# A change to a kernel

A Trainium2 kernel in raw Bass. Each change is traced through the code before it is run; then its result is given, and at the end why.

## The inputs

From the reference program:

~~~python
kernel_name = 'mk_hybrid_d1_jaxref_r8_26ca5f'
~~~

The reference program's inputs, by name, type and shape:

~~~text
L0_attn_a_x: float32 [16, 256, 128]
L0_attn_a_log_A_real: float32 [128, 64]
L0_attn_a_A_imag: float32 [128, 64]
L0_attn_a_C_re: float32 [128, 64]
L0_attn_a_C_im: float32 [128, 64]
L0_attn_a_log_dt: float32 [128]
L0_attn_a_D: float32 [128]
L0_attn_a_ln_w: float32 [128]
L0_attn_a_ln_b: float32 [128]
L0_attn_b_Wqkv: float32 [128, 384]
L0_attn_b_Wout: float32 [128, 128]
L0_ffn_gate_w: float32 [128, 8]
L0_ffn_gate_b: float32 [8]
L0_ffn_w1: float32 [8, 128, 512]
L0_ffn_b1: float32 [8, 512]
L0_ffn_w2: float32 [8, 512, 128]
L0_ffn_b2: float32 [8, 128]
L0_ffn_ws1: float32 [128, 512]
L0_ffn_bs1: float32 [512]
L0_ffn_ws2: float32 [512, 128]
L0_ffn_bs2: float32 [128]
~~~

## The kernel

This version passes the check below. Parts that the changes do not touch are left out, as marked.

~~~python
from contextlib import ExitStack
import numpy as np
import concourse.bass as bass
from concourse import mybir
ALU = mybir.AluOpType
ACT = mybir.ActivationFunctionType
AX = mybir.AxisListType
F32 = mybir.dt.float32
F16 = mybir.dt.float16
BF16 = mybir.dt.bfloat16
I32 = mybir.dt.int32
P = 128
D = 128
NB, SEQ = 16, 256
NT = NB * SEQ // P
TPB = SEQ // P
BANK = 512
# ... lines 18 to 28 left out
NE, HID = 8, 512
NX = NE + 1
MT = HID // P
GT = BANK // P
NG = NT // GT
WS = 1024.0
UN = 8
TS = 2 * P
# ... lines 37 to 39 left out
GRP = 8
NGRP = NT // GRP
ROUTED_IN_ATTENTION = NGRP - 1
STRIDE = NT * P + TS
# ... lines 44 to 46 left out
GH, HG = 4, 4
# ... lines 48 to 51 left out
CT = 8
# ... lines 53 to 88 left out
def front_stage(nc, t):
    with ExitStack() as ctx:
# ... lines 91 to 93 left out
        def carve(*shape):
            n = int(np.prod(shape))
            v = scratch[:, at[0]:at[0] + n]
            at[0] += n
            if len(shape) == 2:
                v = v.rearrange("p (a b) -> p a b", b=shape[1])
            if len(shape) == 3:
                v = v.rearrange("p (a b c) -> p a b c", b=shape[1], c=shape[2])
            return v
# ... lines 103 to 130 left out
        ps = t.psum
# ... lines 132 to 158 left out
        up_mm, hidden, split, down_mm, merged, high, primed = (sem(n) for n in (
            "up_mm", "hidden", "split", "down_mm", "merged", "high", "primed"))
# ... lines 161 to 165 left out
        route = route_program(nc, t, sem, scratch[:, early_at + rows_words:])
# ... lines 167 to 175 left out
        def _(sp):
# ... lines 177 to 206 left out
            for r in regs:
                row = sp.snap(r, min_val=0, max_val=NE * STRIDE - TS)
# ... lines 209 to 214 left out
        def _(pool):
# ... lines 216 to 298 left out
        def _(act):
# ... lines 300 to 330 left out
            def normalise(g):
                act.wait_ge(x_nmr, g + 1)
                for i in range(GRP * g, GRP * g + GRP):
                    ins = nc.scalar.activation(XN[:, i, :], t.RES[:, i, :], ACT.Identity,
                                               bias=m_n.nmr[:, i:i + 1], scale=m_n.rstd[:, i:i + 1])
                ins.then_inc(xn_ready, 1)
# ... lines 337 to 347 left out
            def normal(g):
# ... lines 349 to 355 left out
                nc.scalar.activation(t.ROWS[:, s, 0:D], XN[:, s, :], ACT.Copy).then_inc(row_high, 1)
            def gelu(g):
                act.wait_ge(split, g + 1)
# ... lines 359 to 363 left out
                nc.scalar.activation(H16[:, g % 2, 0], HF[:, g % 2], ACT.Copy).then_inc(high, 1)
# ... lines 365 to 368 left out
            for q in range(4):
                act.wait_ge(kdig_mm, q + 1)
                nc.scalar.activation(KDIG[0:LF, :, 32 * q:32 * q + 32],
                                     ps[4 + q][0:LF, :].rearrange("a (h b) -> a b h", b=LF),
                                     ACT.Copy, scale=2.0).then_inc(kdig_sb, 1)
            normalise(1)
            act.wait_ge(klag_mm, 1)
            nc.scalar.activation(KLAG, ps[5][:, 0:SEQ].rearrange("p (t h) -> p t h", h=D), ACT.Copy).then_inc(klag_sb, 1)
# ... lines 377 to 383 left out
            for k in range(2):
                act.wait_ge(halves_mm, k + 1)
                nc.scalar.activation(t.XT[:, k, 0:GRP * P], ps[k].bitcast(F16), ACT.Copy).then_inc(halves, 1)
# ... lines 387 to 400 left out
        def _(pe):
# ... lines 402 to 427 left out
            def down(g):
                pe.wait_ge(split, g + 3)
                pe.wait_ge(merged, g + 1)
                for j in range(GT):
                    out = ps[4 + g % 2][:, D * j:D * j + D]
                    for m in range(MT):
                        js = slice(P * j, P * j + P)
# ... lines 435 to 439 left out
            def gate(g):
                if g == 0:
                    pe.wait_ge(halves, 2)
                else:
                    pe.wait_ge(turned[g], 16 * GRP)
                    route.logits_taken(pe, g - 1)
                    route.ranks_taken(pe, g - 1)
                route.gate(pe, g, ps[7])
# ... lines 448 to 504 left out
        def _(dve):
# ... lines 506 to 600 left out
            dve.sem_inc(split, 2)
# ... lines 602 to 633 left out
            def statistics(g):
                for tt in range(TPB):
                    dve.wait_ge(inv_mm, 2 * g + tt + 1)
                    for b in range(CB):
                        ins = dve.bn_stats(t.STATS[:, 4 * tt + b, :], CONV[2 * g + tt][:, D * b:D * b + D])
                link(ins)
                mg = rows_of(t.NRM, NT + 8 * g, NT + 8 * g + 8)
                norm_statistics(dve, link, t.STATS[:, 0:8, :], mg).then_inc(r_var, 1)
            def offsets(g):
                mg = rows_of(t.NRM, NT + 8 * g, NT + 8 * g + 8)
                dve.wait_ge(r_rstd, g + 1)
                stt(mg.nmr, mg.mean, -1.0, mg.rstd, ALU.mult, ALU.mult).then_inc(r_nmr, 1)
# ... lines 646 to 681 left out
            def split_step(g):
                dve.wait_ge(down_mm, g + 1)
                dve.wait_ge(high, g + 1)
                tt_(H16[:, g % 2, 1], HF[:, g % 2], H16[:, g % 2, 0], ALU.subtract).then_inc(split, 1)
# ... lines 686 to 744 left out
def tile_list(t, dve, link, E8, LISTS, ends_set, listed):
# ... lines 746 to 750 left out
    last = t.BASE[0:1, NGRP, :]
    link(tt(COUNT, last, t.BASE[0:1, 0, :], ALU.subtract))
    dve.tensor_copy(t.ENDS, last).then_inc(ends_set, 1)
# ... lines 754 to 772 left out
def route_program(nc, t, sem, scratch):
# ... lines 774 to 797 left out
    def gate(pe, g, bank):
        for j in range(GRP):
            s = slice(P * (GRP * g + j), P * (GRP * g + j + 1))
            for k, (x, w) in enumerate(((t.XTH, t.GWH), (t.XTL, t.GWH), (t.XTH, t.GWL))):
                ins = pe.matmul(bank[:, NE * j:NE * j + NE], x[:, s], w, start=(k == 0), stop=(k == 2))
        ins.then_inc(gate_mm, 1)
    def logits_taken(pe, g):
        pe.wait_ge(logits_read, g - part.first + 1)
    def rank(pe, g, bank):
        pe.wait_ge(zeroed, 1)
        pe.wait_ge(chosen_set, g - part.first + 1)
        pe.matmul(bank[:, 0:n + NE], t.BEFORE, CHOSEN.rearrange("p t e -> p (t e)"), start=True, stop=False, skip_group_check=True)
        for j in range(GRP):
            ins = pe.matmul(bank[:, NE * (j + 1):n + NE], t.ONES16,
                            CHOSEN[:, j:j + 1, :].broadcast_to([P, GRP - j, NE]),
                            start=False, stop=(j == GRP - 1), skip_group_check=True)
        ins.then_inc(rank_mm, 1)
# ... lines 815 to 830 left out
    def second(dve, g):
# ... lines 832 to 840 left out
    def positions(dve, g, bank):
# ... lines 842 to 845 left out
        dve.tensor_tensor(t.BASE[:, g + 1, :], bank[:, n:n + NE], base, ALU.add).then_inc(ranks_read, 1)
# ... lines 847 to 851 left out
    def dispatch_first(pool, g, tiles=range(GRP)):
        done = g - part.first
        pool.wait_ge(placed, done + 1)
        pool.wait_ge(iotas, 1 + 2 * done)
        for i in range(GRP * g + tiles.start, GRP * g + tiles.stop):
            nc.gpsimd.indirect_dma_start(xs, bass.IndirectOffsetOnAxis(ap=t.PLACE[:, 0, i:i + 1], axis=0),
                                         ROWI[:, i, :], None).then_inc(sent[i % GRP // (GRP // 2)], 16)
    def dispatch_second(pool, g, halves=range(2)):
# ... lines 860 to 872 left out
    def sent_all(pool, last):
        for h in range(2):
            pool.wait_ge(sent[h], 16 * GRP * (last - part.first))
    part.first = 0
    part.clear, part.gate, part.logits_taken, part.rank, part.ranks_taken = clear, gate, logits_taken, rank, ranks_taken
    part.largest, part.second, part.chosen = largest, second, chosen
    part.logits, part.select, part.positions, part.place = logits, select, positions, place
    part.dispatch, part.sent_all = dispatch, sent_all
    part.dispatch_first, part.dispatch_second = dispatch_first, dispatch_second
    return part
def batch_norm_program(nc, t, sem, route, first):
# ... lines 884 to 917 left out
    def turn(sp, c):
        sp.wait_ge(rows_set, c - first + 1)
        if c - first >= 4:
            landed(sp, c - 4)
        for i in range(TPB * c, TPB * c + TPB):
            sp.dma_start_transpose(t.XT[:, :, P * i:P * i + P], t.ROWS[:, i, 0:2 * D]).then_inc(turned[(c - first) % 4], 16)
    def landed(eng, c):
        eng.wait_ge(turned[(c - first) % 4], 16 * TPB * ((c - first) // 4 + 1))
    part.gpsimd, part.scalar, part.turn, part.landed = gpsimd, scalar, turn, landed
    return part
def shared_stage(nc, t, tag, first):
    with ExitStack() as ctx:
        sem = stage_semaphores(nc, ctx, f"x{tag}_")
        up_mm, hidden, split, down_mm, merged, high, primed = (sem(n) for n in (
# ... lines 932 to 944 left out
        route = route_program(nc, t, sem, at[:, 6 * NE + SLOTS * (NE + 2):])
        route.first = first
# ... lines 947 to 951 left out
        def _(sp):
# ... lines 953 to 959 left out
            for r in regs:
                row = sp.snap(r, min_val=0, max_val=NE * STRIDE - TS)
# ... lines 962 to 966 left out
        def _(pool):
# ... lines 968 to 977 left out
        def _(pe):
# ... lines 979 to 985 left out
            def down(g):
                pe.wait_ge(split, g + 3)
                pe.wait_ge(merged, g + 1)
                for j in range(GT):
                    out = t.psum[4 + g % 2][:, D * j:D * j + D]
                    for m in range(MT):
                        js = slice(P * j, P * j + P)
# ... lines 993 to 1001 left out
            def gate(g):
                pe.wait_ge(turned[g - first], 16 * len(fresh[g - first]))
                if g > first:
                    route.logits_taken(pe, g - 1)
                route.gate(pe, g, t.psum[6])
            def rank(g):
                if g > first:
                    route.ranks_taken(pe, g - 1)
                route.rank(pe, g, t.psum[7])
# ... lines 1011 to 1018 left out
        def _(act):
            def normal(f, tiles):
# ... lines 1021 to 1027 left out
                nc.scalar.activation(t.ROWS[:, s, 0:D], t.XN[:, s, :], ACT.Copy).then_inc(row_high, 1)
# ... lines 1029 to 1033 left out
            for g in range(NG):
                act.wait_ge(split, g + 1)
# ... lines 1036 to 1040 left out
        def _(dve):
# ... lines 1042 to 1047 left out
            dve.sem_inc(split, 2)
# ... lines 1049 to 1064 left out
            def split_step(g):
# ... lines 1066 to 1069 left out
                dve.tensor_tensor(H16[:, g % 2, 1], HF[:, g % 2], H16[:, g % 2, 0], ALU.subtract).then_inc(split, 1)
# ... lines 1071 to 1093 left out
def routed_program(nc, t, tag, sem, back_at):
# ... lines 1095 to 1115 left out
    BACK = [carve(F32, 2, CT, D) for _ in range(NT // CT)]
# ... lines 1117 to 1120 left out
    up_mm, hidden, high, split, down_mm, y_set = (sem(n) for n in (
        "up_mm", "hidden", "high", "split", "down_mm", "y_set"))
    back_in, primed = [sem(f"back_in{i}") for i in range(NT // CT)], sem("primed")
    ps = t.psum
# ... lines 1125 to 1127 left out
    def after(eng, s, n):
        if not (isinstance(n, int) and n <= 0):
            eng.wait_ge(s, n)
# ... lines 1131 to 1172 left out
    def tensor(pe):
# ... lines 1174 to 1195 left out
        def body(k, first, last):
            mine = expert_values(pe, k, 0)
            late = expert_values(pe, k, 1)
# ... lines 1199 to 1220 left out
    def vector(dve):
        def take_out(k, i, e):
            n = k * UN + i
            after(dve, down_mm, n + 1)
            after(dve, y_out[i % 4], written(k, i) - 16 * NHALF)
            dve.tensor_tensor(Y[i % 4], ps[6 + i % 2][:, 0:NHALF * D].rearrange("p (h d) -> p h d", d=D),
                              t.B2[:, e, :].rearrange("p (o d) -> p o d", o=1).broadcast_to([P, NHALF, D]), ALU.add).then_inc(y_set, 1)
        def fetch_bias(i, e):
            dve.tensor_copy(BIAS[i % 4], t.B1[:, e, :]).then_inc(bias_set, 1)
        def body(k, first, last):
            ahead = expert_values(dve, k, 2)
            late = expert_values(dve, k, 1)
# ... lines 1233 to 1237 left out
            for i in range(tiles_of(last)):
# ... lines 1239 to 1243 left out
                dve.tensor_tensor(H16[i % 4][:, 1], HF[i % 2], H16[i % 4][:, 0], ALU.subtract).then_inc(split, 1)
# ... lines 1245 to 1264 left out
        ins = dve.scalar_tensor_tensor(res, routed.BACK[c][:, 0, i % CT], t.WEIGHT[:, 0, i:i + 1], res, ALU.mult, ALU.add)
    return ins
def weigh_second(nc, t, routed, c, tiles):
    for i in tiles:
        row = routed.BACK[c][:, 1, i % CT]
        ins = nc.scalar.activation(row, row, ACT.Copy, scale=t.WEIGHT[:, 1, i:i + 1])
    return ins
def last_stage(nc, t, store):
    with ExitStack() as ctx:
# ... lines 1274 to 1280 left out
        def _(sp):
# ... lines 1282 to 1287 left out
        def _(pool):
            routed.gpsimd(pool)
        @block.tensor
        def _(pe):
            routed.tensor(pe)
        @block.scalar
        def _(act):
# ... lines 1295 to 1300 left out
        def _(dve):
# ... lines 1302 to 1311 left out
def middle_program(nc, t, sem, routed):
    first_added, second_weighted, summed = sem("d_first_added"), sem("d_second_weighted"), sem("d_summed")
    link_step, stats_in, rooted, nmr = sem("d_link"), sem("d_stats"), sem("d_rooted"), sem("d_nmr")
    xn_act, xn_dve, turned, high, low = sem("d_xn_act"), sem("d_xn_dve"), sem("d_turned"), sem("d_high"), sem("d_low")
    part = Bag()
    part.low = low
# ... lines 1318 to 1326 left out
    def second(k):
# ... lines 1328 to 1335 left out
    def weigh(act, k):
        act.wait_ge(routed.back_in[chunk(k)], 32)
        weigh_second(nc, t, routed, chunk(k), tiles(k)).then_inc(second_weighted, 1)
    def first(dve, k):
        dve.wait_ge(routed.back_in[chunk(k)], 32)
        weigh_first(dve, t, routed, chunk(k), tiles(k)).then_inc(first_added, 1)
    def add(dve, k):
        dve.wait_ge(first_added, k + 1)
        dve.wait_ge(second_weighted, k + 1)
        dve.tensor_tensor(t.RES[:, rows(k), :], t.RES[:, rows(k), :], second(k), ALU.add).then_inc(summed, 1)
    def statistics(dve, k):
        dve.wait_ge(summed, k + 1)
        for i in tiles(k):
            ins = dve.bn_stats(t.RSTATS[:, i, :], t.RES[:, i, :])
        link_dve(dve, ins)
        norm_statistics(dve, lambda x: link_dve(dve, x), t.RSTATS[:, rows(k), :], numbers(k)).then_inc(stats_in, 1)
# ... lines 1352 to 1355 left out
    def offsets(dve, k):
        m = numbers(k)
        dve.wait_ge(rooted, k + 1)
        dve.scalar_tensor_tensor(m.nmr, m.mean, -1.0, m.rstd, ALU.mult, ALU.mult).then_inc(nmr, 1)
    def normal_dve(dve, k):
        m, first = numbers(k), PIECES[k][0]
# ... lines 1362 to 1367 left out
        m, first = numbers(k), PIECES[k][0]
# ... lines 1369 to 1373 left out
    def bank(q):
        return t.psum[4 + q] if q < 4 else t.psum[1]
    def turn(pe, q):
# ... lines 1377 to 1380 left out
        if q > 4:
            pe.wait_ge(low, q)
# ... lines 1383 to 1385 left out
    def highs(act, q):
        act.wait_ge(turned, q + 1)
        nc.scalar.activation(t.XTH[:, BANK * q:BANK * (q + 1)], bank(q), ACT.Copy).then_inc(high, 1)
    def lows(dve, q):
        dve.wait_ge(high, q + 1)
        s = slice(BANK * q, BANK * (q + 1))
        dve.tensor_tensor(t.XTL[:, s], bank(q), t.XTH[:, s], ALU.subtract).then_inc(low, 1)
    part.weigh, part.first, part.add, part.statistics, part.root = weigh, first, add, statistics, root
    part.offsets, part.normal_dve, part.normal = offsets, normal_dve, normal
    part.turn, part.highs, part.lows = turn, highs, lows
    return part
def attention_stage(nc, t):
    with ExitStack() as ctx:
        sem = stage_semaphores(nc, ctx, "a_")
        routed = routed_program(nc, t, "f", sem, ARENA - BACK_WORDS)
        middle = middle_program(nc, t, sem, routed)
# ... lines 1402 to 1412 left out
        KST = [carve(F16, HG, SEQ) for _ in range(3)]
        DENSE = [carve(F16, 4, SEQ) for _ in range(2)]
        PR = [carve(F32, 3, BANK) for _ in range(2)]
# ... lines 1416 to 1427 stand in the diff
        XH = t.XTH.rearrange("p (b n) -> p b n", n=SEQ)
# ... lines 1429 to 1434 stand in the diff
            "proj", "v_mm", "highs_set", "parts", "vset", "m_mm", "m_red", "m16", "mt_mm", "mrow_set"))
        dense_out, qk_in = [sem(f"dense_out{i}") for i in range(2)], [sem(f"qk_in{i}") for i in range(3)]
        mrow_in = [sem(f"mrow_in{h}") for h in range(2)]
        (st_mm, exps, av_mm, ot_set, ft_mm, att, fa_mm, att_hi, att_lo, fo_mm, added) = (sem(n) for n in (
            "st_mm", "exps", "av_mm", "ot_set", "ft_mm", "att", "fa_mm", "att_hi", "att_lo", "fo_mm", "added"))
        block = ctx.enter_context(nc.Block())
        def after(eng, s, n):
            if not (isinstance(n, int) and n <= 0):
                eng.wait_ge(s, n)
        assert at[0] + ROUTE_WORDS <= ARENA - BACK_WORDS
# ... lines 1445 to 1456 stand in the diff
        def _(sp):
            for r in range(3):
                sp.dma_start(t.dram["spread"][r][:, 3], t.dram["fixed_rows"]).then_inc(consts_in, 16)
            routed.sync(sp)
            sp.wait_ge(consts_in, 48)
# ... lines 1462 to 1486 stand in the diff
                    load_qk(b + 2)
            body(-2, 0, STAGES[-2])
            pipeline(sp, body)
            for c in range(NB - 5, NB - 1):
                batches.landed(sp, c)
        @block.gpsimd
        def _(pool):
            words = [v.rearrange("p G g n -> p (G g n)").bitcast(F32) for v in QPAD]
            for v in (*words, V32[0], V32[1], IDB, MASKB, MASKT):
# ... lines 1496 to 1499 left out
            nc.gpsimd.affine_select(out=IDB, in_=IDB, compare_op=ALU.not_equal, fill=1.0, base=0,
                                    pattern=[[-1, P]], channel_multiplier=1).then_inc(masks, 1)
            nc.gpsimd.affine_select(out=MASKB, in_=MASKB, compare_op=ALU.is_ge, fill=-1.0e30, base=0,
                                    pattern=[[0, GH], [-1, P]], channel_multiplier=1).then_inc(masks, 1)
            nc.gpsimd.affine_select(out=MASKT, in_=MASKT, compare_op=ALU.is_ge, fill=-1.0e30, base=0,
                                    pattern=[[0, GH], [1, P]], channel_multiplier=-1).then_inc(masks, 1)
            routed.gpsimd(pool)
            for k in range(len(PIECES)):
                middle.root(pool, k)
            route.clear(pool)
# ... lines 1510 to 1519 stand in the diff
            def project(c):
                if c < TPB:
                    pe.wait_ge(middle.low, 1)
                for k in range(2):
                    out, ws = ps[0][:, SEQ * k:SEQ * k + SEQ], slice(D * k, D * k + D)
                    for i, (w, x) in enumerate(((t.QKWH, XH), (t.QKWH, XL), (t.QKWL, XH))):
                        ins = pe.matmul(out, w[:, ws], x[:, c, :], start=(i == 0), stop=(i == 2))
                ins.then_inc(proj, 1)
            def values(c):
                for tile in range(TPB):
                    js = slice(P * tile, P * tile + P)
# ... lines 1531 to 1563 stand in the diff
                    after(pe, mrow_in[G // 2], 64 * b + 64)
                if b == 0 and G == 0:
                    pe.wait_ge(middle.low, 4)
                after(pe, exps, 4 * b + G)
# ... lines 1568 to 1577 stand in the diff
                    after(pe, vset, b + 1)
                if G % 2 == 0:
                    after(pe, ot_set, 2 * b - 1 + G // 2)
                half = ps[4][:, SEQ * (G % 2):SEQ * (G % 2) + SEQ]
                for g in range(GH):
                    out = half[32 * g:32 * g + 32, :]
                    early = PR[G % 2][:, g // 2, SEQ * (g % 2):SEQ * (g % 2) + SEQ]
                    late = PR[G % 2][:, 2, P * g:P * g + P]
                    pe.matmul(out, V32[q][:, 0, 4 * G + g, :], early, start=True, stop=False)
                    ins = pe.matmul(out[:, P:2 * P], V32[q][:, 1, 4 * G + g, :], late, start=False, stop=True)
                ins.then_inc(av_mm, 1)
            def turn_back(b, q, tile):
# ... lines 1590 to 1595 stand in the diff
                    ins = pe.transpose(ps[1][:, P * G:P * G + P], OT[q][:, G, P * tile:P * tile + P], t.ID)
                ins.then_inc(ft_mm, 1)
            def turn_out(b):
                after(pe, att, 2 * b + 2)
                for tile in range(TPB):
                    ins = pe.transpose(ps[1][:, P * tile:P * tile + P], ATT[:, tile, :], t.ID)
                ins.then_inc(fa_mm, 1)
            def project_out(b):
                after(pe, att_lo, b + 1)
                for tile in range(TPB):
                    js, out = slice(P * tile, P * tile + P), slice(SEQ + P * tile, SEQ + P * tile + P)
                    for i, (x, w) in enumerate(((ATH, t.VOWH), (ATL, t.VOWH), (ATH, t.VOWL))):
# ... lines 1608 to 1614 stand in the diff
                    if G == 0 and second:
                        if first:
                            after(pe, parts, b + 2)
                        if gate_group(b - 1) is not None:
                            route.logits_taken(pe, gate_group(b - 1))
                        if rank_group(b - 1) is not None:
                            route.ranks_taken(pe, rank_group(b - 1))
# ... lines 1622 to 1654 stand in the diff
                        after(pe, mrow_set, 2 * b + 3)
                        route.gate(pe, gate_group(b), ps[0])
# ... lines 1657 to 1669 stand in the diff
            middle.turn(pe, 1)
            pe.wait_ge(cast, 1)
            pipeline(pe, body)
        @block.scalar
        def _(act):
# ... lines 1675 to 1684 left out
            def highs(c):
                after(act, proj, c + 1)
                if c >= 2:
                    act.wait_ge(dense_out[c % 2], 48 * (c // 2))
                nc.scalar.activation(DENSE[c % 2][:, 1:3], ps[0].rearrange("p (k n) -> p k n", n=SEQ), ACT.Copy).then_inc(highs_set, 1)
            def store_qk(c):
                to = t.dram["spread"][c % 3].rearrange("k c d g G n -> c (d g G) k n")
                words = DENSE[c % 2].rearrange("p k n -> p (k n)").bitcast(F32).rearrange("p (k n) -> p k n", k=4)
                if c >= 3:
                    act.wait_ge(qk_in[c % 3], 80 * (c // 3))
                act.wait_ge(parts, c + 1)
                act.dma_start(to[0], words[:, 1:3]).then_inc(dense_out[c % 2], 16)
                act.dma_start(to[1], words[:, 1:4:2]).then_inc(dense_out[c % 2], 16)
                act.dma_start(to[2], words[:, 0:3:2]).then_inc(dense_out[c % 2], 16)
            def values(c, r):
                after(act, v_mm, c + 1)
                nc.scalar.activation(V32[r][:, :, :, 0:8], ps[1][:, 0:SEQ].rearrange("p (t h d) -> p t h d", t=TPB, d=8),
                                     ACT.Copy).then_inc(vset, 1)
# ... lines 1703 to 1711 stand in the diff
                after(act, av_mm, 4 * b + 2 * half + 2)
                nc.scalar.activation(OT[q][:, 2 * half:2 * half + 2, :], ps[4].rearrange("p (g n) -> p g n", n=SEQ),
                                     ACT.Copy).then_inc(ot_set, 1)
            def out_high(b):
# ... lines 1716 to 1722 stand in the diff
                    if G == 2 and first:
# ... lines 1724 to 1750 stand in the diff
            middle.weigh(act, 3)
            middle.weigh(act, 4)
# ... lines 1753 to 1755 left out
        def _(dve):
# ... lines 1757 to 1760 left out
            middle.statistics(dve, 0)
# ... lines 1762 to 1764 left out
            middle.statistics(dve, 1)
            middle.lows(dve, 0)
            middle.first(dve, 2)
            tt, ts, stt = dve.tensor_tensor, dve.tensor_scalar, dve.scalar_tensor_tensor
            def split(c):
# ... lines 1770 to 1789 stand in the diff
            def normalise(b, tile):
                after(dve, ft_mm, 2 * b + tile + 1)
                src = ps[1].rearrange("p (h d) -> p h d", d=32)
                dve.reciprocal(RC[:, tile, :], src[:, :, 8]).then_inc(rc_set, 1)
                dve.wait_ge(rc_set, 2 * b + tile + 1)
                tt(ATT[:, tile, :].rearrange("p (h d) -> p h d", d=8), src[:, :, 0:8],
                   RC[:, tile, :].rearrange("p (h o) -> p h o", o=1).broadcast_to([P, NH, 8]), ALU.mult).then_inc(att, 1)
            def statistics(b):
                after(dve, added, b + 1)
                for tile in range(TPB):
                    ins = dve.bn_stats(t.RSTATS[:, TPB * b + tile, :], t.RES[:, TPB * b + tile, :])
                ins.then_inc(row_stats, 1)
            def out_low(b):
                after(dve, att_hi, b + 1)
                tt(ATL, ps[1][:, 0:SEQ], ATH, ALU.subtract).then_inc(att_lo, 1)
            def add(b):
# ... lines 1806 to 1821 stand in the diff
                        route.largest(dve, rank_group(b))
                    if G == 1 and rank_group(b) is not None:
                        route.second(dve, rank_group(b))
                    if G == 2 and rank_group(b) is not None:
                        route.chosen(dve, rank_group(b))
                    if G == HG - 1 and rank_group(b) is not None:
                        route.positions(dve, rank_group(b), ps[0])
                    if G == 0 and rank_group(b - 1) is not None:
# ... lines 1830 to 1855 stand in the diff
            middle.statistics(dve, 2)
            middle.lows(dve, 1)
            middle.first(dve, 3)
            middle.offsets(dve, 2)
            middle.add(dve, 3)
            pipeline(dve, body)
def host_tables():
    c = {}
    s = np.arange(SEQ)
# ... lines 1865 to 1881 left out
    c["rank"] = np.tile(np.arange(NE, 0, -1.0), (P, 1))
# ... lines 1883 to 1896 left out
def build(nc, dram):
    with ExitStack() as ctx:
        t = Bag()
        t.dram = dram
        def sb(name, shape, dt=F32):
            return ctx.enter_context(nc.sbuf_tensor(name, shape, dt))
# ... lines 1903 to 1909 left out
        t.psum_all = ctx.enter_context(nc.psum_tensor("banks", [P, 8, BANK], F32))[:]
# ... lines 1911 to 1921 left out
        t.ID16, t.ONES16, t.BEFORE = sb("ID16", [P, P], F16)[:], sb("ONES16", [P, P], F16)[:], sb("BEFORE", [P, P], F16)[:]
# ... lines 1923 to 1967 left out
~~~

## The check

Each version is built for the chip and then run in the instruction-level simulator with its race detector on. The run must end, and the outputs must be finite and agree with the reference within bounds. A version can fail by a data race, a semaphore race, a deadlock, NaN or inf, wrong values, a read of memory that it has not written, or a refusal by the build. The simulator fills memory that was never written with NaN and refuses most reads of bytes that still belong to an earlier tile.

## Change 1, to the kernel above

~~~diff
--- before.py
+++ after.py
@@ -1416,12 +1416,12 @@
         OT = [carve(F32, HG, SEQ) for _ in range(2)]
         ATT = carve(F32, TPB, D)
         ATH, ATL = carve(F16, SEQ), carve(F16, SEQ)
-        MX = carve(F32, 2, TPB, GH, 2)
-        M16 = carve(F16, 2, TPB, GH, 2, 2)
-        MROW = [carve(F16, SEQ) for _ in range(2)]
+        MX = carve(F32, 2, TPB, 2, GH)
+        M16 = carve(F16, 2, TPB, 2, GH, 2)
+        MROW = [carve(F16, 2, SEQ) for _ in range(2)]
         RC = carve(F32, TPB, NH)
         at[0] = max(at[0], routed.words)
-        QPAD = [carve(F16, HG, GH, SEQ) for _ in range(3)]
+        QPAD = [carve(F16, 2, HG, SEQ) for _ in range(3)]
         V32 = [carve(F32, TPB, NH, 32) for _ in range(2)]
         IDB, MASKB, MASKT = carve(BF16, P), carve(BF16, GH, P), carve(BF16, GH, P)
         ID16 = t.ID16
@@ -1429,6 +1429,10 @@
         XL = t.XTL.rearrange("p (b n) -> p b n", n=SEQ)
         RESB = t.RES.rearrange("p (b t) d -> p b (t d)", t=TPB)
         ps = t.psum
+        HALF = P // 2
+        PAIR = [slice(HALF * a, HALF * a + HALF) for a in range(2)]
+        SPAN = P // GH
+        MAX_ROW = 26
         (consts_in, cleared, masks, cast, m_high, rc_set) = (sem(n) for n in (
             "consts_in", "cleared", "masks", "cast", "m_high", "rc_set"))
         (proj, v_mm, highs_set, parts, vset, m_mm, m_red, m16, mt_mm, mrow_set) = (sem(n) for n in (
@@ -1445,12 +1449,12 @@
         route = route_program(nc, t, sem, t.arena[:, at[0]:])
         batches = batch_norm_program(nc, t, sem, route, 0)
         row_stats, turned_batch = sem("row_stats"), sem("turned_batch")
-        STAGES = {b: (0 <= b < NB, -1 <= b < NB - 1, b < NB - 2, 1 <= b) for b in range(-2, NB + 1)}
+        STAGES = {b: (0 <= b < NB, -1 <= b < NB - 1, b < NB - 2, 1 <= b <= NB, 2 <= b) for b in range(-2, NB + 2)}
         def pipeline(eng, body):
-            for b in range(-1, NB + 1):
+            for b in range(-1, NB + 2):
                 body(b, b % 2, STAGES[b])
         def gate_group(b):
-            return (b - 5) // 4 if b >= 5 and (b - 5) % 4 == 0 and (b - 5) // 4 < ROUTED_IN_ATTENTION else None
+            return (b - 6) // 4 if b >= 6 and (b - 6) % 4 == 0 and (b - 6) // 4 < ROUTED_IN_ATTENTION else None
         def rank_group(b):
             return gate_group(b - 1)
         @block.sync
@@ -1462,25 +1466,25 @@
             sp.wait_ge(cleared, 8)
             def load_qk(c):
                 sp.wait_ge(dense_out[c % 2], 48 * (c // 2 + 1))
-                after(sp, st_mm, 4 * (c - 2))
+                after(sp, st_mm, 8 * (c - 2))
                 q, k = (t.dram["spread"][c % 3][i] for i in range(2))
-                sp.dma_start(KST[c % 3].bitcast(F32), k.rearrange("c d g G n -> (c d g) G n")).then_inc(qk_in[c % 3], 16)
+                sp.dma_start(KST[c % 3].bitcast(F32).rearrange("p G n -> p (G n)"),
+                             k.rearrange("c d g G n -> g (c d) (G n)")).then_inc(qk_in[c % 3], 16)
                 q = q.rearrange("c d g G n -> g (c d) G n")
                 for g in range(GH):
-                    sp.dma_start(QPAD[c % 3][g:P:GH, :, g, :].bitcast(F32), q[g]).then_inc(qk_in[c % 3], 16)
+                    sp.dma_start(QPAD[c % 3][SPAN * g:SPAN * g + SPAN, g % 2, :, :].bitcast(F32), q[g]).then_inc(qk_in[c % 3], 16)
             def spread_m(c, r, h):
                 after(sp, mrow_set, 2 * c + h + 1)
                 for g in range(GH):
-                    row = GH * 26 + g
-                    sp.dma_start(QPAD[c % 3][row:row + GH + 1:GH, 2 * h:2 * h + 2, g, :],
-                                 MROW[h][4 * g:4 * g + 4, :]).then_inc(mrow_in[h], 16)
+                    row = SPAN * g + MAX_ROW
+                    sp.dma_start(QPAD[c % 3][row:row + 2, g % 2, 2 * h:2 * h + 2, :],
+                                 MROW[h][2 * g:2 * g + 2]).then_inc(mrow_in[h], 16)
             def body(b, q, stages):
-                second, first, projections, output = stages
+                second, first, projections, output, last = stages
                 if second:
                     spread_m(b, q, 1)
-                if 2 <= b <= NB:
-                    sp.wait_ge(v_mm, b - 1)
-                    batches.turn(sp, b - 2)
+                if 3 <= b <= NB + 1:
+                    batches.turn(sp, b - 3)
                 if first:
                     spread_m(b + 1, 1 - q, 0)
                 if projections:
@@ -1510,10 +1514,11 @@
             for c in range(NB - 1):
                 pool.wait_ge(row_stats, c + 1)
                 batches.gpsimd(pool, c)
-                if c >= 5 and (c - 5) % 4 == 0:
-                    route.dispatch_first(pool, (c - 5) // 4)
                 if c >= 6 and (c - 6) % 4 == 0:
-                    route.dispatch_second(pool, (c - 6) // 4)
+                    route.dispatch_first(pool, (c - 6) // 4)
+                if c >= 7 and (c - 7) % 4 == 0:
+                    route.dispatch_second(pool, (c - 7) // 4)
+            route.dispatch_second(pool, ROUTED_IN_ATTENTION - 1)
             route.sent_all(pool, ROUTED_IN_ATTENTION)
         @block.tensor
         def _(pe):
@@ -1531,33 +1536,26 @@
                     for i, (x, w) in enumerate(((XH, t.VOWH), (XL, t.VOWH), (XH, t.VOWL))):
                         ins = pe.matmul(ps[1][:, js], x[:, c, js], w[:, 0:D], start=(i == 0), stop=(i == 2))
                 ins.then_inc(v_mm, 1)
-            def maxima(c, r, G, blocks):
-                if G == 0 and 0 in blocks:
+            def maxima(c, G, tile):
+                first = 1 - tile
+                if G == 0 and first == 0:
                     after(pe, qk_in[c % 3], 80 * (c // 3 + 1))
-                for k in blocks:
-                    n = 3 * G + k
-                    bank = ps[2 + n % 2]
-                    after(pe, m_red, 12 * c + n - 1)
-                    if k == 0:
-                        pe.matmul(bank, IDB, MASKB.rearrange("p g n -> p (g n)"), start=True, stop=False)
-                        for g in range(GH):
-                            ins = pe.matmul(bank[:, P * g:P * g + P], QPAD[c % 3][:, G, g, 0:P], KST[c % 3][:, G, 0:P],
-                                            start=False, stop=(g == GH - 1))
-                    else:
-                        out = bank.rearrange("p (h t n) -> p h t n", t=TPB, n=P)
-                        pe.matmul(out[:, :, 1, :], IDB, MASKB[:, 0:2, :], start=True, stop=False, skip_group_check=True)
-                        for h in range(2):
-                            g = 2 * (k - 1) + h
-                            for tile in range(TPB):
-                                ins = pe.matmul(out[:, h, tile, :], QPAD[c % 3][:, G, g, P:2 * P],
-                                                KST[c % 3][:, G, P * tile:P * tile + P], start=False,
-                                                stop=(h == 1 and tile == 1), skip_group_check=True)
-                    ins.then_inc(m_mm, 1)
+                after(pe, m_red, 8 * c + 2 * G + first)
+                keys, queries = P * tile + P, slice(P * tile, P * tile + P)
+                for a in range(2):
+                    out = ps[2 + a][:, 0:2 * keys].rearrange("p (s n) -> p s n", n=keys)[:, :, P * tile:P * tile + P]
+                    pe.matmul(out, IDB, MASKB[:, 0:2, :], start=True, stop=False, skip_group_check=True)
+                for s in range(2):
+                    for a in range(2):
+                        ins = pe.matmul(ps[2 + a][:, keys * s:keys * s + keys], QPAD[c % 3][PAIR[a], s, G, queries],
+                                        KST[c % 3][PAIR[a], G, 0:keys], start=False, stop=(s == 1), skip_group_check=True)
+                ins.then_inc(m_mm, 1)
             def turn_maxima(c, h):
                 after(pe, m16, 2 * c + h + 1)
-                for tile in range(TPB):
-                    ins = pe.transpose(ps[0].bitcast(F16)[0:16, P * tile:P * tile + P],
-                                       M16[:, h, tile].rearrange("p g c h -> p (g c h)"), ID16)
+                for i in range(2):
+                    for tile in range(TPB):
+                        ins = pe.transpose(ps[0].bitcast(F16)[0:8, SEQ * i + P * tile:SEQ * i + P * tile + P],
+                                           M16[:, h, tile, i].rearrange("p g c -> p (g c)"), ID16)
                 ins.then_inc(mt_mm, 1)
             def scores(b, q, G):
                 if G % 2 == 0:
@@ -1568,10 +1566,18 @@
                 for a in range(2):
                     out = ps[5 + a].rearrange("p (h t n) -> p h t n", t=TPB, n=P)
                     pe.matmul(out[:, :, 0, :], IDB, MASKT[:, 0:2, :], start=True, stop=False, skip_group_check=True)
-                    pe.matmul(ps[5 + a], KST[b % 3][:, G, 0:P], QPAD[b % 3][:, G, 2 * a:2 * a + 2, :], start=False, stop=True,
-                              skip_group_check=True)
-                pe.matmul(ps[7], IDB, MASKT.rearrange("p g n -> p (g n)"), start=True, stop=False)
-                pe.matmul(ps[7], KST[b % 3][:, G, P:2 * P], QPAD[b % 3][:, G, :, P:2 * P], start=False, stop=True).then_inc(st_mm, 1)
+                pe.matmul(ps[7], IDB, MASKT.rearrange("p g n -> p (g n)"), start=True, stop=False, skip_group_check=True)
+                def early(a):
+                    return pe.matmul(ps[5 + a], KST[b % 3][PAIR[a], G, 0:P], QPAD[b % 3][PAIR[a], :, G, :], start=False,
+                                     stop=True, skip_group_check=True)
+                def late(a):
+                    return pe.matmul(ps[7][:, SEQ * a:SEQ * a + SEQ], KST[b % 3][PAIR[a], G, P:2 * P],
+                                     QPAD[b % 3][PAIR[a], :, G, P:2 * P], start=False, stop=True, skip_group_check=True)
+                late(1).then_inc(st_mm, 1)
+                early(0)
+                early(1)
+                pe.wait_ge(st_mm, 8 * b + 2 * G + 1)
+                late(0).then_inc(st_mm, 1)
             def weigh(b, q, G):
                 after(pe, exps, 4 * b + G + 1)
                 if G == 0:
@@ -1590,6 +1596,7 @@
                 if tile == 0:
                     after(pe, ot_set, 2 * b + 2)
                     after(pe, added, b)
+                    after(pe, vset, min(b + 3, NB))
                 else:
                     after(pe, att, 2 * b + 1)
                 for G in range(HG):
@@ -1608,7 +1615,7 @@
                         ins = pe.matmul(ps[1][:, out], x[:, js], w[:, D:2 * D], start=(i == 0), stop=(i == 2))
                 ins.then_inc(fo_mm, 1)
             def body(b, q, stages):
-                second, first, projections, output = stages
+                second, first, projections, output, last = stages
                 for G in range(HG):
                     if second:
                         scores(b, q, G)
@@ -1622,33 +1629,35 @@
                         after(pe, mrow_set, 2 * b + 1)
                         turn_maxima(b, 1)
                     if G == 2 and first:
+                        after(pe, mrow_set, 2 * b + 2)
                         if projections:
                             after(pe, parts, b + 3)
                         turn_maxima(b + 1, 0)
-                    if isinstance(b, int) and b == -1 and G == 0:
+                    if G == 0 and output:
+                        weigh(b - 1, 1 - q, HG - 1)
+                    if G >= 1 and second:
+                        weigh(b, q, G - 1)
+                    if b == -1 and G == 0:
                         pe.wait_ge(masks, 5)
                     if first:
-                        maxima(b + 1, 1 - q, G, (0, 1))
-                    if projections and G == 0:
+                        maxima(b + 1, G, 1)
+                    if projections and G == 1:
                         after(pe, mrow_set, 2 * b + 2)
                         after(pe, parts, b + 2)
                         project(b + 2)
-                    if first:
-                        maxima(b + 1, 1 - q, G, (2,))
-                    if b == -1 and G == 0:
-                        middle.turn(pe, 2)
-                        middle.turn(pe, 3)
+                    if G == 0 and last:
+                        project_out(b - 2)
+                    if b == 1 and G == 0:
+                        middle.turn(pe, NG - 1)
+                        pe.wait_ge(middle.low, NG)
+                    if G == 0 and first:
+                        after(pe, att_lo, b - 1)
+                        values(b + 1)
                     if output:
-                        if G == 0 and second:
-                            after(pe, vset, b + 1)
-                        if G < TPB:
-                            turn_back(b - 1, 1 - q, G)
-                        elif G == 2:
+                        if 1 <= G <= TPB:
+                            turn_back(b - 1, 1 - q, G - 1)
+                        elif G == 3:
                             turn_out(b - 1)
-                        else:
-                            project_out(b - 1)
-                    if second:
-                        weigh(b, q, G)
                     if G == HG - 1 and gate_group(b) is not None:
                         for c in range(4 * gate_group(b), 4 * gate_group(b) + 4):
                             batches.landed(pe, c)
@@ -1657,13 +1666,15 @@
                     if G == HG - 1 and rank_group(b) is not None:
                         after(pe, mrow_set, 2 * b + 3)
                         route.rank(pe, rank_group(b), ps[0])
-                    if b == 0:
-                        middle.turn(pe, 4 + G)
-                    if first and G == HG - 1:
-                        after(pe, added, b)
-                        if b == 0:
-                            pe.wait_ge(middle.low, NG)
-                        values(b + 1)
+                    if first:
+                        maxima(b + 1, G, 0)
+                    if b == -1 and G == 0:
+                        middle.turn(pe, 2)
+                        middle.turn(pe, 3)
+                    if b == 0 and G >= 1:
+                        if G == 1:
+                            pe.wait_ge(vset, 2)
+                        middle.turn(pe, 3 + G)
             routed.tensor(pe)
             middle.turn(pe, 0)
             body(-2, 0, STAGES[-2])
@@ -1703,9 +1714,10 @@
             def maxima_rows(c, h):
                 after(act, mt_mm, 2 * c + h + 1)
                 after(act, mrow_in[h], 64 * c)
-                nc.scalar.activation(MROW[h][0:16, :], ps[0].bitcast(F16)[0:16, 0:SEQ], ACT.Copy).then_inc(mrow_set, 1)
+                nc.scalar.activation(MROW[h][0:8], ps[0].bitcast(F16)[0:8, 0:2 * SEQ].rearrange("p (h n) -> p h n", n=SEQ),
+                                     ACT.Copy).then_inc(mrow_set, 1)
             def expo(b, G):
-                after(act, st_mm, 4 * b + G + 1)
+                after(act, st_mm, 8 * b + 2 * G + 2)
                 after(act, av_mm, 4 * b + G - 1)
                 nc.scalar.activation(PR[G % 2], t.psum_all[:, 5:8, :], ACT.Exp, scale=1.0 / LOGIT).then_inc(exps, 1)
             def take_out(b, q, half):
@@ -1716,7 +1728,7 @@
                 after(act, fa_mm, b + 1)
                 nc.scalar.activation(ATH, ps[1][:, 0:SEQ], ACT.Copy).then_inc(att_hi, 1)
             def body(b, q, stages):
-                second, first, projections, output = stages
+                second, first, projections, output, last = stages
                 for G in range(HG):
                     if G == 0 and second:
                         maxima_rows(b, 1)
@@ -1724,27 +1736,30 @@
                         maxima_rows(b + 1, 0)
                     if second:
                         expo(b, G)
-                    if projections and G == 0:
+                    if output and G == 0:
+                        take_out(b - 1, 1 - q, 1)
+                    if second and G == 2:
+                        take_out(b, q, 0)
+                    if b == 1 and G == 0:
+                        middle.highs(act, NG - 1)
+                    if first and G == 0:
+                        values(b + 1, 1 - q)
+                    if projections and G == 1:
                         highs(b + 2)
-                    if 2 <= b <= NB and G == 1:
+                        store_qk(b + 2)
+                    if output and G == 3:
+                        out_high(b - 1)
+                    if 2 <= b <= NB and G == 3:
                         batches.scalar(act, b - 2)
-                    if projections and G == 1:
-                        store_qk(b + 2)
-                    if output and G == 2:
-                        out_high(b - 1)
-                    if second and G % 2 == 1:
-                        take_out(b, q, G // 2)
                     if b == -1 and G == 0:
                         middle.highs(act, 2)
                         middle.highs(act, 3)
                     if b == -1 and G == 3:
                         middle.normal(act, 3)
-                    if b == 0:
-                        middle.highs(act, 4 + G)
+                    if b == 0 and G >= 1:
+                        middle.highs(act, 3 + G)
                     if b == 0 and G == 1:
                         middle.normal(act, 4)
-                if first:
-                    values(b + 1, 1 - q)
             body(-2, 0, STAGES[-2])
             middle.normal(act, 1)
             middle.highs(act, 1)
@@ -1770,20 +1785,21 @@
                 after(dve, highs_set, c + 1)
                 tt(DENSE[c % 2][:, 0:4:3], ps[0].rearrange("p (k n) -> p k n", n=SEQ), DENSE[c % 2][:, 1:3],
                    ALU.subtract).then_inc(parts, 1)
-            def reduce(c, G):
-                for k in range(3):
-                    n = 3 * G + k
-                    after(dve, m_mm, 12 * c + n + 1)
-                    if k == 0:
-                        out, src = MX[:, G // 2, 0, :, G % 2], ps[2 + n % 2].rearrange("p (g n) -> p g n", n=P)
-                    else:
-                        out, src = MX[:, G // 2, 1, 2 * (k - 1):2 * k, G % 2], ps[2 + n % 2].rearrange("p (g n) -> p g n", n=SEQ)
-                    dve.tensor_reduce(out, src, AX.X, ALU.max).then_inc(m_red, 1)
+            def reduce(c, G, between=lambda: None):
+                for tile in (1, 0):
+                    first = 1 - tile
+                    after(dve, m_mm, 8 * c + 2 * G + first + 1)
+                    keys = P * tile + P
+                    src = t.psum_all[:, 2:4, 0:2 * keys].rearrange("p a (s n) -> p a s n", n=keys)
+                    dve.tensor_reduce(MX[:, G // 2, tile, G % 2, :].rearrange("p (a s) -> p a s", s=2), src, AX.X,
+                                      ALU.max).then_inc(m_red, 1)
+                    if tile == 1:
+                        between()
             def split_maxima(c, h):
-                after(dve, m_red, 12 * c + 6 * h + 6)
+                after(dve, m_red, 8 * c + 4 * h + 4)
                 after(dve, mt_mm, 2 * c + h - 1)
-                mx = MX[:, h].rearrange("p t g h -> p (t g) h")
-                hi_m, lo_m = (M16[:, h, :, :, i, :].rearrange("p t g h -> p (t g) h") for i in range(2))
+                mx = MX[:, h].rearrange("p t h g -> p (t h g)")
+                hi_m, lo_m = (M16[:, h, :, :, :, i].rearrange("p t h g -> p (t h g)") for i in range(2))
                 ts(hi_m, mx, -1.0 / 1024, None, ALU.mult).then_inc(m_high, 1)
                 after(dve, m_high, 2 * c + h + 1)
                 stt(lo_m, mx, -1.0 / 1024, hi_m, ALU.mult, ALU.subtract).then_inc(m16, 1)
@@ -1806,16 +1822,29 @@
                 after(dve, fo_mm, b + 1)
                 stt(RESB[:, b, :], ps[1][:, SEQ:2 * SEQ], 1.0 / (WQ * WQ), RESB[:, b, :], ALU.mult, ALU.add).then_inc(added, 1)
             def body(b, q, stages):
-                second, first, projections, output = stages
+                second, first, projections, output, last = stages
+                def between(G):
+                    if G == 0 and last:
+                        add(b - 2)
+                        if b <= NB:
+                            statistics(b - 2)
+                    if output and 1 <= G <= TPB:
+                        normalise(b - 1, G - 1)
+                    if b == -1 and G == 2:
+                        middle.offsets(dve, 3)
+                        middle.first(dve, 4)
+                        middle.add(dve, 4)
+                    if b == 0 and G == 0:
+                        middle.statistics(dve, 4)
+                    if b == 0 and G == 1:
+                        middle.offsets(dve, 4)
+                    if b == 1 and G == 0:
+                        middle.lows(dve, NG - 1)
                 for G in range(HG):
                     if first:
-                        reduce(b + 1, G)
-                    if output and G == HG - 1:
-                        add(b - 1)
-                    if projections and G == 0:
-                        split(b + 2)
-                    if output and G == HG - 1:
-                        statistics(b - 1)
+                        reduce(b + 1, G, lambda: between(G))
+                    else:
+                        between(G)
                     if G == HG - 1 and gate_group(b) is not None:
                         route.logits(dve, gate_group(b), ps[0])
                     if G == 0 and rank_group(b) is not None:
@@ -1830,26 +1859,17 @@
                         route.place(dve, rank_group(b - 1))
                     if first and G % 2 == 1:
                         split_maxima(b + 1, G // 2)
-                    if output:
-                        if G < TPB:
-                            normalise(b - 1, G)
-                        elif G == 2:
-                            out_low(b - 1)
+                    if projections and G == 1:
+                        split(b + 2)
+                    if output and G == 3:
+                        out_low(b - 1)
                     if b == -1 and G == 0:
                         middle.statistics(dve, 3)
                     if b == -1 and G == 1:
                         middle.lows(dve, 2)
                         middle.lows(dve, 3)
-                    if b == -1 and G == 2:
-                        middle.offsets(dve, 3)
-                        middle.first(dve, 4)
-                        middle.add(dve, 4)
-                    if b == 0 and G == 0:
-                        middle.statistics(dve, 4)
-                    if b == 0 and G == 1:
-                        middle.offsets(dve, 4)
-                    if b == 0:
-                        middle.lows(dve, 4 + G)
+                    if b == 0 and G >= 1:
+                        middle.lows(dve, 3 + G)
             body(-2, 0, STAGES[-2])
             middle.normal_dve(dve, 1)
             middle.add(dve, 2)
~~~

### Trace

1. Hunks in order.
 - Carves: MX, M16 and MROW are re-indexed; MROW doubles to [P,2,SEQ]; QPAD halves to [P,2,HG,SEQ].
 - Constants HALF, PAIR, SPAN=32 and MAX_ROW=26 are new.
 - STAGES gains `last`; the pipeline runs b=-1..17; `gate_group` moves from 5 to 6.
 - sync: `load_qk` (KST, QPAD, `st_mm`), `spread_m` (MROW, `mrow_in`), and `turn(b-3)` without the `v_mm` wait.
 - gpsimd: both dispatches come one batch later.
 - PE `maxima`: banks 2 and 3, `m_mm`, `m_red`. `turn_maxima`: bank 0, rows 0:8.
 - PE `scores`: banks 5..7, two `st_mm` per G. `turn_back` gains a `vset` wait.
 - PE body: weigh, project, values, project_out and middle turns are reordered (banks 0, 1, 4, and banks 6 and 7 for turns 2 and 3).
 - ACT: `maxima_rows`, `expo` and the body order change.
 - DVE: `reduce`, `split_maxima` and the body with `between` change.

2. Layout of q and k. Is the head-group block the same in every buffer? Old rows were `(c d g)`, so fixed row 26 of g sat at 4*26+g. New rows are `g (c d)`, at 32g+26. QPAD takes g at partitions 32g..32g+31, slot g%2. PAIR[a] holds g=2a and 2a+1, and slot s leaves the other g's rows at the values set by clearing, so the product selects g=2a+s. KST's load writes [128,512] from [4,32,512], equal in element count and order. The old `spread_m` likewise copied [4,SEQ] into [2,2,SEQ], so unequal ranks with equal counts were already accepted. Consistent.

3. Maxima rows. The `turn_maxima` input `M16[:, h, tile, i]` as `(g c)` gives row 2g+c, with column SEQ*i+P*tile. `MROW[h][2g:2g+2]` is [c,i,n], matching the target rows 26 and 27, G=2h+i. `MX[..., G % 2, :]` as `(a s)` gives g=2a+s, and the source banks 2+a with slot s agree. This closes.

4. `maxima` banks. Tile 1: keys=256, and the mask lands on columns 128:256 of each s with start=True, clearing the bank's bits. The products then add in the diagonal block and overwrite the rest. Tile 0: keys=128, and the mask covers all 256 columns. Row tile a writes only bank 2+a, so two row tiles never share a bank. `m_red` >= 8c+2G+first requires every earlier reduce; for c=1, G=2, first=1 that is 13, and 8+4+1=13 reduces precede. Ordered.

5. `scores` puts both row tiles into bank 7. Can late(0) overlap late(1)? The Trainium skill's PSUM page warns that different row tiles in one bank collide. Between them stands `pe.wait_ge(st_mm, 8 * b + 2 * G + 1)`, and late(1) carries exactly that increment. early(0) and early(1) use banks 5 and 6. The TensorE page says matmuls complete in program order, so late(0)'s increment, 8b+2G+2, covers all of them, and `expo` waits for that number. `load_qk(c)` waits 8(c-2), meaning all scores of c-3. No collision.

6. Bank 1. At b=0, `values(1)` has `after(pe, att_lo, -1)`, which is no wait. Does ACT still read `values(0)`? Before it, `scores(0,0)` waits `mrow_in[0]` 64, which needs `maxima_rows(0,0)` at ACT b=-1 G=2, later in ACT's in-order queue than `values(0)` at G=0. Then turn 4 waits `vset` 2, turns 5..7 wait `low`, and at b=1 `pe.wait_ge(middle.low, NG)` precedes `values(2)`. For b=5, G=1, `turn_back(4)` waits `added` 4 and `vset` 7, so `project_out(3)` and `values(6)` have been read. `values(6)` itself waited `att_lo` 4, which ends the reads of columns 0:256. Covered.

7. Could b=1, G=0 form a cycle? PE: scores, weigh(0,3), maxima tile 1, turn(7), wait low 8. ACT: expo, take_out(0,1), highs(7), values(2). DVE: reduce tile 1, then `between` with lows(7), then reduce tile 0. Each need is issued before the wait that depends on it. No cycle. At b=2, `project_out(0)` needs `att_lo` 1 from DVE b=1 G=3, and `add(0)` follows inside `between(0)`. Also fine.

8. Batch turns. SP b=3 runs turn(0), which needs `rows_set` 1 from gpsimd, behind `batches.scalar(act, 0)` on ACT at b=2 G=3, after `statistics(0)` at DVE b=2 G=0. The gate at b=6 needs chunks 0..3; turn(3) is in SP's b=6 body. Chunk c of XT was read by `values(c)` and `project(c)` before `added` reached c+1, on which the statistics depend, so dropping `v_mm` costs nothing.

9. Bank 0 with the shifted gate. NT=32, GRP=8, NGRP=4, ROUTED_IN_ATTENTION=3. `gate_group` is not None at b=6, 10, 14. `rank_group(b)=gate_group(b-1)` is not None at b=7, 11, 15. Earlier these were 5, 9, 13 and 6, 10, 14. Both PE uses keep `after(pe, mrow_set, 2 * b + 3)`. What does `mrow_set` reach? Each `maxima_rows` adds 1. `maxima_rows(b,1)` runs for `second`, b=0..15, 16 times. `maxima_rows(b+1,0)` runs for `first`, b=-1..14, 16 times. The total is 32.
 - b=7, rank: needs 17, from `maxima_rows(8,0)` in the same body. Met.
 - b=14, gate: needs 31, from `maxima_rows(15,0)`. Met.
 - b=15, rank: `first` is -1 <= 15 < 15, false, so no `maxima_rows(16,0)` exists. The wait needs 33 against a total of 32.
 The old last rank, at b=14, needed 31 and was met.

10. Can anything printed skip or feed that wait? `after` skips only integers <= 0. `rank_group(15)`: 14>=6, 8%4==0, 8//4=2<3, so the block is taken at G=3. Extra increments of `mrow_set` would have to stand in omitted lines, but `maxima_rows`, `spread_m` (2c+h+1) and the turn guards all use the unprimed count. PE therefore stops before `route.rank(2)`.

11. Consequences. DVE `positions` at b=15 G=3 reads rank counts that never come. PE never issues weigh(15,3), and no printed action of ACT, SP or gpsimd raises `mrow_set` past 32. The hang holds on every schedule.

12. Dispatch. Groups go at c=6, 10, 14, second halves at c=7 and 11, and the final call follows the loop; the counts fit. It would simply wait on the missing rank of group 2.

13. Weighing: the row-tiled banks, layouts and bank 1 hand-overs close. One fault remains and is certain: the shifted third rank at b=15 waits for `mrow_set` 33 while only 32 increments exist. The forecast is a hang late in the attention stage.

Verdict before the run: it deadlocks (chance of passing: 4 in 100).

### Result

The version failed with a data race.

~~~text
PsumBankConflict: PSUM bank conflict (core 0): PE WRITE(banks) and the earlier Activation READ(banks) both use PSUM bank 4, partitions 0-31, and nothing orders them: the earlier instruction is Activation instruction #458 and engine PE is only synchronized with Activation instructions through #457.
Prior Instruction I-12051 : ACT Activation wait:S[a_av_mm]>=2 out=[dt.float32@ARENA_set+5632:[[27648, 128], [1, 512]]] in=[dt.float32@banks_set+2048:[[4096, 128], [1, 512]], 0, 1, 0] func=ActivationFunctionType.Copy  update:S[a_ot_set]++1
Current Instruction I-8776 :  PE Matmult wait:S[a_exps]>=3 out=[dt.float32@banks_set+2048:[[4096, 32], [1, 256]]] in=[dt.float32@ARENA_set+2560:[[27648, 128], [1, 256]], dt.float32@ARENA_set+12592:[[27648, 128], [1, 32]]] start_tensor_calc=True stop_tensor_calc=False tile_size=(128, 32) tile_position=(0, 0) 
~~~

## Trying a fix

PE's `weigh(0, q, 2)`, the `exps>=3` matmul, overwrites bank 4 beside ACT's `take_out(0, q, 0)`, the `av_mm>=2` read (#458). The change put that read after `expo(b, 2)`, so `exps` no longer covers it. The guard `2 * b - 1 + G // 2` is then 0 and skipped. G=0 and G=2 need `ot_set` 2b and 2b+1, after either half. The same slip: `values(b + 1)` follows `project_out(b - 2)` into bank 1 beside `add(b - 2)`, having lost its `added` wait; `added` b-1 restores it. Step 9 of the trace found the rank wait of 33 against 32: the last bank 0 reader there is increment 32. `if b <= NB` also drops `statistics(15)`, which the shared stage likely uses; the passing version ran it.

~~~diff
--- before.py
+++ after.py
@@ -1584,5 +1584,5 @@
                     after(pe, vset, b + 1)
                 if G % 2 == 0:
-                    after(pe, ot_set, 2 * b - 1 + G // 2)
+                    after(pe, ot_set, 2 * b + G // 2)
                 half = ps[4][:, SEQ * (G % 2):SEQ * (G % 2) + SEQ]
                 for g in range(GH):
@@ -1653,4 +1653,5 @@
                     if G == 0 and first:
                         after(pe, att_lo, b - 1)
+                        after(pe, added, b - 1)
                         values(b + 1)
                     if output:
@@ -1665,5 +1666,5 @@
                         route.gate(pe, gate_group(b), ps[0])
                     if G == HG - 1 and rank_group(b) is not None:
-                        after(pe, mrow_set, 2 * b + 3)
+                        after(pe, mrow_set, min(2 * b + 3, 2 * NB))
                         route.rank(pe, rank_group(b), ps[0])
                     if first:
@@ -1827,6 +1828,5 @@
                     if G == 0 and last:
                         add(b - 2)
-                        if b <= NB:
-                            statistics(b - 2)
+                        statistics(b - 2)
                     if output and 1 <= G <= TPB:
                         normalise(b - 1, G - 1)
~~~

Each `ot_set` count now names the read that empties bank 4, and its two `weigh` calls precede the wait in PE order. `added` b-1 needs only `project_out(b - 2)` and the tile 1 maxima, both issued earlier, so no cycle appears. Rank 2 stops at 32, which exists. The risk lies in left-out lines of the shared stage and of the middle turns, and in another hand-over that the early stop hid. A pass is likelier than not. Chance of passing: 77 in 100.

The patched version passed the check.

The pass bears out the `ot_set` guard for bank 4; the patched version was not run on a chip. That hunk cures the race. No run tested the `added`, `min(2 * b + 3, 2 * NB)` or `statistics` hunks alone, and the last rests on a guess at left-out lines. "needs only" is too narrow: the wait also needs DVE's earlier queue.

## Why change 1 failed

The deciding rule is in the message, and the Trainium skill's PSUM page agrees: two engines in one bank and quadrant at once collide, with error 1004 and wrong data.

Before the change, `take_out` of half 0 ran at G=1, ahead of `expo(b, 2)`, so the `exps` wait implied that the bank had been read. Now both instructions only follow the same `exps` increment and nothing orders one after the other, PE's having just `scores(0, q, 3)` ahead of it, so on a chip too no wait protects the read.

The trace in hindsight. No step visited bank 4. Step 1 listed "banks 0, 1, 4", and step 7 quoted "expo, take_out(0,1)" only to look for a cycle. Substituting b=0, G=2 into the guard in `weigh`, and setting the result beside ACT's new order, shows the race.

Step 13's "One fault remains" is false, and so is its forecast of a hang as the first failure: the race comes at b=0.

Step 6's "Covered" and step 13's claim that the bank 1 hand-overs close are false too. From b=2 on, `after(pe, att_lo, b - 1)` does not wait for DVE's read of columns 256:512; the removed `after(pe, added, b)` kept the earlier order safe. No run showed this fault.

The count in steps 9 to 11 stands on the printed lines, though no run reported that hang: the simulator stopped earlier, and the patched version asks for 32 there.

To carry over. When an engine's reads are moved behind an instruction whose semaphore another engine waits on, recompute the explicit guard of each buffer or PSUM bank that those reads empty, for every trip, and note the first trips, where a count of 0 or less is skipped. A guard that is one short may have been covered only by the old queue order.
